# A change to a kernel

A Trainium2 kernel in raw Bass. Each change is traced through the code before it is run; then its result is given, and at the end why.

## The inputs

From the reference program:

~~~python
kernel_name = 'mk_adaln_d1_jaxref_r4_6dfda8'
~~~

The reference program's inputs, by name, type and shape:

~~~text
L0_attn_x: float32 [2, 2048, 256]
L0_attn_W_qkv: float32 [768, 256]
L0_attn_b_qkv: float32 [768]
L0_attn_W_out: float32 [256, 256]
L0_attn_b_out: float32 [256]
L0_ffn_W1: float32 [256, 1024]
L0_ffn_b1: float32 [1024]
L0_ffn_A1: float32 [3, 256, 8]
L0_ffn_B1: float32 [3, 8, 1024]
L0_ffn_R1: float32 [256, 3]
L0_ffn_W2: float32 [1024, 256]
L0_ffn_b2: float32 [256]
L0_ffn_A2: float32 [3, 1024, 8]
L0_ffn_B2: float32 [3, 8, 256]
L0_ffn_R2: float32 [1024, 3]
L0_c: float32 [2, 256]
L0_wmod: float32 [256, 1536]
~~~

## The kernel

This version passes the check below. Parts that the changes do not touch are left out, as marked.

~~~python
from contextlib import ExitStack
import concourse.bass as bass
from concourse import mybir
P = 128
F32 = mybir.dt.float32
F32R = mybir.dt.float32r
BF16 = mybir.dt.bfloat16
ALU = mybir.AluOpType
ACT = mybir.ActivationFunctionType
AX = mybir.AxisListType.X
B, S, D = 2, 2048, 256
NH, HD = 16, 16
FF = 1024
E, R = 3, 8
ER = E * R
ZC = ER + E
ZP = ZC + 1
LR = 96
KC, FC = D // P, FF // P
T = B * S
BLK = 512
TT = BLK // P
NBLK = T // BLK
# ... lines 24 to 27 left out
HG = NH // GH
NG = B * HG
NJ = S // BLK
STACK = 64
MROWS = 2
ROWS = STACK - MROWS
UNITS = [(g, J) for g in range(NG) for J in (range(NJ) if g % 2 == 0 else range(NJ - 1, -1, -1))]
NU = len(UNITS)
STEPS = [(u, t) for u, (g, J) in enumerate(UNITS) for t in range(4 * (J + 1))]
NS = len(STEPS)
FIRST = {u: min(n for n in range(NS) if STEPS[n][0] == u) for u in range(NU)}
LAST = {u: max(n for n in range(NS) if STEPS[n][0] == u) for u in range(NU)}
LAST_OF_G = {g: max(LAST[u] for u in range(NU) if UNITS[u][0] == g) for g in range(NG)}
# ... lines 41 to 45 left out
def diagonal(n):
    u, t = STEPS[n]
    return t >= 4 * UNITS[u][1]
def max_events():
    tiles = []
    for u, (g, J) in enumerate(UNITS):
        mine = [(u, r, (p,), cb, BLK, False) for r in range(4) for p in range(2) for cb in range(J)]
        for r in range(4):
            mine += [(u, r, ps, J, (r + 1) * P, True) for ps in (((0, 1),) if r < 2 else ((0,), (1,)))]
        tiles += [("max",) + m for m in mine]
    ends = {max(i for i, m in enumerate(tiles) if m[1] == u): u for u in range(NU)}
    events = []
    for i, m in enumerate(tiles):
        events.append(m)
        for lag, kind in ((4, "turn"), (3, "low"), (2, "high"), (1, "neg")):
            if i - lag in ends:
                events.append((kind, ends[i - lag]))
    for lag in range(1, 5):
        for k, kind in ((1, "neg"), (2, "high"), (3, "low"), (4, "turn")):
# ... lines 65 to 83 stand in the diff
def blocks_of(g):
# ... lines 85 to 99 stand in the diff
    return FIRST_LOAD[g] + PARTS * (max(blocks_of(g).index(j) for j in range(J + 1)) + 1) + 2
def slots():
    ready = [0]
    for e in range(NF):
        ready.append(ready[-1] + fill_work(e))
    at = [0]
    for n in range(NS):
        at.append(at[-1] + step_work(n))
    ends = {u: max(1, FIRST[u] - LEAD) for u in range(1, NU)}
    done = TURN_FILL[0] + 1 + 4
    out = [range(0, done)]
    for n in range(NS):
        pace = max([0] + [(ready[TURN_FILL[u] + 1] - ready[done]) / (at[ends[u]] - at[n])
                          for u in range(1, NU) if ends[u] > n])
        upto, first = ready[done] + pace * step_work(n), done
        while done < NF and ready[done + 1] <= upto + fill_work(done) / 2 and loaded_before(done) <= n:
            done += 1
        if n + 1 == NS:
# ... lines 118 to 125 stand in the diff
STORE_R = {g: min(NS, LAST_OF_G[g] + PV_LAG + 10) for g in range(NG)}
BLOCKS = [J for J in range(NJ)] + [NJ + J for J in range(NJ - 1, -1, -1)]
W_PIECES = 8
W_STEP, W_FROM = 6, 10
CLEARS = 16
def until(eng, sem, count):
    if count > 0:
        eng.wait_ge(sem, count)
def build_program(nc, x, cT, wmod, wqkvT, bqkv, bv, woutT, bout, w1, b1, ar1, bl1, w2, b2, ar2, bl2, out):
    qk_parts = nc.dram_tensor("qk_parts", [2, 2, D, T], F32, kind="Internal").ap()
    o_all = nc.dram_tensor("o_all", [B, HG, P, S], F32, kind="Internal").ap()
    rden_rows = nc.dram_tensor("rden_rows", [B, NJ, NH, BLK], F32, kind="Internal").ap()
    with ExitStack() as whole:
        def sem(name):
            return whole.enter_context(nc.semaphore(name))
        ps = whole.enter_context(nc.psum_tensor("ps", [P, 8, BLK], F32))
        base = (nc.sbuf_base + 31) // 32 * 32
        class Region:
            def __init__(self, start):
                self.at = start
            def __call__(self, name, shape, dt=F32):
                size = 2 if dt == BF16 else 4
                for n in shape[1:]:
                    size *= n
                t = nc.alloc_sbuf_tensor_at(name, shape, dt, offset=self.at)
                self.at += (size + 31) // 32 * 32
                return t
            def pair(self, name, shape):
                return tuple(self(f"{name}_{h}", shape, F32R) for h in ("hi", "lo"))
        keep = Region(base)
        wout_p = keep.pair("wout", [P, KC, D])
        ar1_p = keep.pair("ar1", [P, KC, ZP])
        bl1_s = keep("bl1_s", [LR, FF], F32R)
        bl2_s = keep("bl2_s", [LR, D], F32R)
        b1_sb = keep("b1_sb", [P, FC])
        gates = keep("gates", [P, 2, B, D])
# ... lines 162 to 164 left out
        ident = keep("ident", [P, P])
# ... lines 166 to 182 left out
        kst, qst = [stacks("kst0", [P, 2, S], F32R)], [stacks("qst0", [P, 2, S], F32R)]
# ... lines 184 to 204 left out
        parts = a("parts", [P, 2, 2, 2 * KC, BLK], F32R)
# ... lines 206 to 210 left out
        w1_p = w.pair("w1", [P, KC, FF])
        w2_p = w.pair("w2", [P, FC, D + ZP])
# ... lines 213 to 233 stand in the diff
        f = Region(bufs_at)
        HRING = 4
        hidf = f("hidf", [P, HRING, BLK])
        hid = f.pair("hid", [P, FC, BLK])
        gmax = f("gmax", [P, TT])
        gexp = f("gexp", [P, TT, E])
        gsum = f("gsum", [P, TT])
        zf = f("zf", [P, TT, ER])
        zg = f("zg", [P, 2, TT, LR])
        zgT1 = f("zgT1", [LR, 2, BLK], F32R)
        zgT2 = f("zgT2", [LR, BLK], F32R)
        hT2.append(f.pair("hT2_1", [P, KC, BLK]))
# ... lines 246 to 251 stand in the diff
        c_in, wmod_in, wqkv_in, bias_in = sem("c_in"), sem("wmod_in"), sem("wqkv_in"), sem("bias_in")
        small_in, pad_in, x_in = sem("small_in"), sem("pad_in"), [sem(f"x_in{q}") for q in range(2)]
        consts, tables, padded, exp_c, silu_done = sem("consts"), sem("tables"), sem("padded"), sem("exp_c"), sem("silu_done")
        setup, w_hi, w_lo = sem("setup"), sem("w_hi"), sem("w_lo")
        small_hi, small_lo = sem("small_hi"), sem("small_lo")
# ... lines 257 to 266 left out
        fill_done, max_red, neg_done, m_high, m_low = (
            sem("fill_done"), sem("max_red"), sem("neg_done"), sem("m_high"), sem("m_low"))
        m_in = [sem(f"m_in{q}") for q in range(2)]
        st_done, exp_done, pv_done, o_out = (
            sem("st_done"), sem("exp_done"), sem("pv_done"), sem("o_out"))
        o_stored = [sem(f"o_stored{q}") for q in range(2)]
        rden_done = sem("rden_done")
        rden_stored = [sem(f"rden_stored{q}") for q in range(2)]
# ... lines 275 to 281 stand in the diff
        (zg_set, o_norm, o_hi, o_lo, p_done, xbias_done, x1_done, x1b_done, var2, std2, xhat2_done, xT2,
         h2_out, h2_lo, z1_done, z1_sub, z1_exp, zg1_done, zg1_turned, zg1_copied, f1_done, f1_out, hid_lo_done,
# ... lines 284 to 290 left out
        T_BANK, V_BANK, QK_BANK, COL_BANK = 0, 2, 4, 7
        S_BANK, L_BANK, L_BUFS, O_BANK = 0, 4, 3, 7
        H_BANK, Y_BANK = 2, 4
# ... lines 294 to 310 left out
        def product(pe, out, lhs, rhs, chunks, start=True, stop=True):
            for k in range(chunks):
                for n, (i, j) in enumerate(PASSES):
                    last = pe.matmul(out, lhs(i, k), rhs(j, k), start=(start and k == 0 and n == 0),
                                     stop=(stop and k == chunks - 1 and n == len(PASSES) - 1))
            return last
# ... lines 317 to 340 left out
        with nc.Block() as block:
            @block.sync
            def _(sp):
# ... lines 344 to 412 left out
                def load_w(k):
                    until(sp, ffn_lo, 2 * k)
                    cols = slice(k % (W_PIECES // KC) * (KC * FF // W_PIECES), (k % (W_PIECES // KC) + 1) * (KC * FF // W_PIECES))
                    r0 = k // (W_PIECES // KC) * P
                    sp.dma_start(w1_in[:], w1[r0:r0 + P, cols]).then_inc(w_in, 16)
                    sp.dma_start(w2_in[:, 0:D], w2[k * P:(k + 1) * P, :]).then_inc(w_in, 16)
                    sp.dma_start(w2_in[:, D:D + ZC], ar2[k * P:(k + 1) * P, :]).then_inc(w_in, 16)
# ... lines 420 to 430 stand in the diff
                    sp.dma_start(xs2[:, q], xb_in[n]).then_inc(x2_in[q], 16)
                for n in range(NS):
# ... lines 433 to 460 left out
                for g in range(NG):
                    if STORE_R[g] == NS:
                        store_rden(g)
# ... lines 464 to 473 stand in the diff
                        load(i + 3)
# ... lines 475 to 477 left out
            def _(pool):
# ... lines 479 to 574 left out
                for n in range(NS):
                    if n % W_STEP == 5 and 0 <= n // W_STEP - W_FROM < W_PIECES:
                        split_w(n // W_STEP - W_FROM)
                    for g in range(NG - 2):
                        if n == LAST_OF_G[g] + PV_LAG + 2:
# ... lines 580 to 586 stand in the diff
                    pool.tensor_tensor(xs2[:, q], xs2[:, q], boutg[:, b:b + 1, :].broadcast_to((P, TT, D)),
                                       ALU.add).then_inc(xbias_done, 1)
# ... lines 589 to 592 left out
                def base_y(i):
                    q = i % 2
                    pool.wait_ge(y_gated, i + 1)
                    pool.wait_ge(x1b_done, i + 1)
# ... lines 597 to 607 stand in the diff
                pool.tensor_tensor(hT2[0][1][:], hf2[:], hT2[0][0][:].bitcast(F32), ALU.subtract).then_inc(h2_lo, 1)
# ... lines 609 to 618 left out
            def _(pe):
# ... lines 620 to 681 left out
                def mask_queries(bank, col):
                    for half in range(2):
                        for par in range(2):
                            rows = slice(par * STACK, (par + 1) * STACK)
# ... lines 686 to 688 left out
                def mask_keys(heads):
                    for half in range(2):
                        for n, h in heads:
                            rows = slice(h % 2 * STACK, (h % 2 + 1) * STACK)
                            last = pe.matmul(ps[:, L_BANK + (4 * n + h) % L_BUFS, 0:P], eye_h[rows, half, :],
# ... lines 694 to 709 stand in the diff
                                     ident[:]).then_inc(fill_done, 1)
                        return
# ... lines 712 to 731 stand in the diff
                        for par in range(2):
# ... lines 733 to 744 stand in the diff
                        g, J = UNITS[u]
# ... lines 746 to 749 left out
                        rows = slice(h % 2 * STACK, h % 2 * STACK + ROWS + MROWS)
# ... lines 751 to 758 left out
                def values(n, part=None):
# ... lines 760 to 776 left out
                    if part != 0:
                        last.then_inc(pv_done, 1)
                pe.wait_ge(h_out, NBLK * 2 * KC)
# ... lines 780 to 823 stand in the diff
                    pe.wait_ge(xhat2_done, i + 1)
                    for k in range(KC):
                        for t in range(TT):
                            last = pe.transpose(ps[:, T_BANK + k, t * P:(t + 1) * P],
# ... lines 828 to 852 stand in the diff
                    for e, (u, v, m) in enumerate(order):
                        if t == 0 and (u, v) != (0, 1):
# ... lines 855 to 862 stand in the diff
                    pe.wait_ge(zg2_copied, i + 1)
                    pe.wait_ge(y_gated, i + 1)
                    for t in range(TT):
# ... lines 866 to 882 stand in the diff
                            turn_gated(1, i - 1, zg2_done, zg2_turned)
# ... lines 884 to 901 left out
            def _(act):
# ... lines 903 to 942 left out
                def copy_out(u):
                    act.wait_ge(pv_done, LAST[u] + 1)
                    until(act, o_stored[u % 2], 16 * O_DMAS * (u // 2))
                    act.copy(o_sb[:, u % 2, :], ps[:, O_BANK, :]).then_inc(o_out, 1)
# ... lines 947 to 956 stand in the diff
                        i = 4 * n + h
                        act.wait_ge(st_done, i + 1)
                        act.activation(prob[:, n % P_BUFS, h, 0:width], ps[:, L_BANK + i % L_BUFS, 0:width],
# ... lines 960 to 970 stand in the diff
                        act.wait_ge(xT2, (i - 1) * KC + k + 1)
                        until(act, h2_lo, i)
# ... lines 973 to 1005 stand in the diff
                        if m == 5 and i + 1 < NBLK:
# ... lines 1007 to 1014 stand in the diff
                ready = Links(dve, setup)
# ... lines 1016 to 1019 left out
                def rescale(n):
# ... lines 1021 to 1089 left out
                def negative(u):
                    J = UNITS[u][1]
# ... lines 1092 to 1107 left out
                def invert(g):
                    for q in range(2):
                        dve.wait_ge(o_stored[q], 16 * O_DMAS * NJ // 2 * (g + 1))
# ... lines 1111 to 1119 stand in the diff
                                             gates[:, 0, b:b + 1, :].broadcast_to((P, TT, D)), ALU.mult)
                def add_x(i):
# ... lines 1122 to 1140 left out
                def front_modulate(e):
                    b = BLOCKS[0] // NJ
                    dve.wait_ge(fill_done, e + 1)
                    for k in range(KC):
                        last = dve.tensor_scalar(hf2[:, k, :], ps[:, S_BANK + 2 * (e % 2) + k, :],
                                                 mod[:, b, 2, k:k + 1], mod[:, b, 3, k:k + 1], ALU.mult, ALU.add)
# ... lines 1147 to 1152 stand in the diff
                        while INVERT[done] < SLOT_OF[FILL_OF[i]] - 1:
# ... lines 1154 to 1166 left out
                    if ev[0] == "rescale":
# ... lines 1168 to 1211 stand in the diff
                    dve.wait_ge(z2_done, i + 1)
# ... lines 1213 to 1216 left out
                def result(i):
# ... lines 1218 to 1222 left out
                    dve.tensor_tensor(y[:, q], y[:, q], y_low[:], ALU.add).then_inc(y_done, 1)
                attention_over(dve)
# ... lines 1225 to 1237 stand in the diff
                    if back:
                        result(i - 1)
# ... lines 1240 to 1255 left out
def kernel(**inputs):
# ... lines 1257 to 1272 left out
    for name in _NAMES:
        arr = np.ascontiguousarray(laid[name])
        arrays[f"in_{name}"] = arr
        args.append(nc.dram_tensor(f"in_{name}", arr.shape, mybir.dt.from_np(arr.dtype), kind="ExternalInput").ap())
# ... lines 1277 to 1280 left out
~~~

## The check

Each version is built for the chip and then run in the instruction-level simulator with its race detector on. The run must end, and the outputs must be finite and agree with the reference within bounds. A version can fail by a data race, a semaphore race, a deadlock, NaN or inf, wrong values, a read of memory that it has not written, or a refusal by the build. The simulator fills memory that was never written with NaN and refuses most reads of bytes that still belong to an earlier tile.

## Change 1, to the kernel above

~~~diff
--- before.py
+++ after.py
@@ -65,19 +65,14 @@
             if k >= lag and len(tiles) - 1 + lag - k in ends:
                 events.append((kind, ends[len(tiles) - 1 + lag - k]))
     return events
-def with_front(events):
-    def tile(u, k):
-        return [i for i, ev in enumerate(events) if ev[:2] == ("max", u)][k]
-    at = {tile(NU - 3, 17): ("project", 0), tile(NU - 2, 6): ("rescale", 0), tile(NU - 1, 0): ("turn_x", 0)}
-    return [x for i, ev in enumerate(events) for x in ([at[i]] if i in at else []) + [ev]]
-EVENTS = with_front(max_events())
-FILLS = [i for i, ev in enumerate(EVENTS) if ev[0] in ("max", "turn", "project", "turn_x")]
-FILL_OF = {i: e for e, i in enumerate(FILLS)}
+EARLY_H = 4
+FRONT = [(285, ("project", 0)), (290, ("rescale", 0)), (292, ("turn_x", 0)), (295, ("route", 0)), (297, ("weigh", 0)),
+         (299, ("gates", 0))] + [(302 + 4 * m, ("hidden", m)) for m in range(EARLY_H)]
+FRONT_FILLS = ("project", "turn_x", "route", "gates", "hidden")
+EVENTS = max_events()
+FILLS = [i for i, ev in enumerate(EVENTS) if ev[0] in ("max", "turn")]
 NF = len(FILLS)
-LAST_FILL = {u: max(e for e, i in enumerate(FILLS) if EVENTS[i][:2] == ("max", u)) for u in range(NU)}
 TURN_FILL = {u: next(e for e, i in enumerate(FILLS) if EVENTS[i] == ("turn", u)) for u in range(NU)}
-TURN_X_FILL = next(e for e, i in enumerate(FILLS) if EVENTS[i][0] == "turn_x")
-LOAD_FRONT, ROOT_FRONT = LAST_OF_G[NG - 3] + 22, FIRST[NU - 4] + 14
 LEAD = 3
 PART_DMAS, PARTS = 3, 4
 FIRST_LOAD = {1: 2} | {g: LAST_OF_G[g - 2] + 1 for g in range(2, NG)}
@@ -85,15 +80,11 @@
     return [J for h, J in UNITS if h == g]
 def fill_work(e):
     ev = EVENTS[FILLS[e]]
-    if ev[0] in ("project", "turn_x"):
-        return 4000 if ev[0] == "project" else 1100
     return 300 if ev[0] == "turn" else 2 * len(ev[3]) * ev[5] + 60
 def step_work(n):
     return BLK - skip_of(n) + 512
 def loaded_before(e):
     ev = EVENTS[FILLS[e]]
-    if ev[0] in ("project", "turn_x"):
-        return LAST_OF_G[NG - 2] + 4
     g, J = UNITS[ev[1]]
     if ev[0] == "turn" or g < 1:
         return 0
@@ -118,8 +109,35 @@
             done = NF
         out.append(range(first, done))
     return out
-ORDER = slots()
+def with_front(order):
+    slot_of = {FILLS[e]: s for s, es in enumerate(order) for e in es}
+    events, slots, todo = [], [], list(FRONT)
+    for i, ev in enumerate(EVENTS):
+        while i in slot_of and todo and todo[0][0] + 1 < slot_of[i]:
+            slots.append(todo[0][0] + 1)
+            events.append(todo.pop(0)[1])
+        slots.append(slot_of[i] if i in slot_of else None)
+        events.append(ev)
+    for n, ev in todo:
+        slots.append(n + 1)
+        events.append(ev)
+    return events, slots
+EVENTS, slots_of_events = with_front(slots())
+FILLS = [i for i, ev in enumerate(EVENTS) if ev[0] in ("max", "turn") + FRONT_FILLS]
+FILL_OF = {i: e for e, i in enumerate(FILLS)}
+NF = len(FILLS)
+ORDER = [[e for e, i in enumerate(FILLS) if slots_of_events[i] == s] for s in range(NS + 1)]
 SLOT_OF = {e: s for s, es in enumerate(ORDER) for e in es}
+LAST_FILL = {u: max(e for e, i in enumerate(FILLS) if EVENTS[i][:2] == ("max", u)) for u in range(NU)}
+TURN_FILL = {u: next(e for e, i in enumerate(FILLS) if EVENTS[i] == ("turn", u)) for u in range(NU)}
+FRONT_FILL = {EVENTS[i]: e for e, i in enumerate(FILLS) if EVENTS[i][0] in FRONT_FILLS}
+TURN_X_FILL = FRONT_FILL["turn_x", 0]
+LOAD_FRONT = LAST_OF_G[NG - 3] + 22
+ROOT_FRONT, GATE_FRONT = SLOT_OF[FRONT_FILL["project", 0]] + 3, SLOT_OF[FRONT_FILL["route", 0]] + 1
+HIDDEN_STEP = {SLOT_OF[FRONT_FILL["hidden", m]]: m for m in range(EARLY_H)}
+def pieces_of(es):
+    parts = {"project": TT, "route": TT, "turn_x": KC, "hidden": KC}
+    return [(e, k) for e in es for k in range(parts.get(EVENTS[FILLS[e]][0], 1))]
 STORE_M = {u: SLOT_OF[TURN_FILL[u]] for u in range(NU)}
 STORE_O = {u: min(NS, LAST[u] + PV_LAG + 2) for u in range(NU)}
 INVERT = {g: min(NS, LAST_OF_G[g] + PV_LAG + 8) for g in range(NG)}
@@ -213,21 +231,27 @@
         bufs_at = w.at
         kst.append(w("kst1", [P, 2, S], F32R))
         qst.append(w("qst1", [P, 2, S], F32R))
+        vw_at = w.at
         vw = w("vw", [P, 2, S // P, GH, 2 * HD])
         prob = w("prob", [P, P_BUFS, GH, BLK])
         o_sb = w("o_sb", [P, 2, BLK])
+        w_in_at = w.at
         w1_in = w("w1_in", [P, KC * FF // W_PIECES])
         w2_in = w("w2_in", [P, D + ZP])
         assert w.at <= nc.sbuf_usable_end, w.at
         room = Region(rest_at)("room", [P, 4, 2 * B * D])
         f = Region(v_at)
         xs2 = f("xs2", [P, 2, TT, D])
-        o_raw = f("o_raw", [P, 2, KC, BLK])
-        rd = f("rd", [P, 2, KC, BLK])
+        o_raw_at = f.at
+        o_raw = [f(f"o_raw{q}", [P, KC, BLK]) for q in range(2)]
+        rd_at = f.at
+        rd = [f(f"rd{q}", [P, KC, BLK]) for q in range(2)]
         oT = f.pair("oT", [P, KC, BLK])
         x1 = f("x1", [P, 2, TT, D])
         x1b = f("x1b", [P, 2, TT, D])
+        xhat2_at = f.at
         xhat2 = f("xhat2", [P, TT, D])
+        hf2_at = f.at
         hf2 = f("hf2", [P, KC, BLK])
         hT2 = [f.pair("hT2_0", [P, KC, BLK])]
         assert f.at <= rest_at
@@ -246,6 +270,22 @@
         y_low = f("y_low", [P, TT, D])
         y = f("y", [P, 2, TT, D])
         assert f.at <= nc.sbuf_usable_end, f.at
+        over = Region(vw_at)
+        hid_front = [over.pair(f"hid_{m}", [P, BLK]) for m in range(2)]
+        for m, at in ((2, o_raw_at), (3, rd_at)):
+            hid_front.append(Region(at).pair(f"hid_{m}", [P, BLK]))
+        zg_front = Region(xhat2_at)("zg_front", [P, TT, LR])
+        hidf_front = Region(hf2_at)("hidf_front", [P, KC, BLK])
+        over = Region(w_in_at)
+        zgT_front = over("zgT_front", [LR, BLK], F32R)
+        z_front = over("z_front", [P, TT, 32])
+        zf_front = over("zf_front", [P, TT, ER])
+        gexp_front = over("gexp_front", [P, TT, E])
+        gmax_front = over("gmax_front", [P, TT])
+        gsum_front = over("gsum_front", [P, TT])
+        assert over.at <= nc.sbuf_usable_end
+        def hid_at(i, m, h):
+            return hid_front[m][h][:] if i == 0 and m < EARLY_H else hid[h][:, m, :]
         xb_in = x.rearrange("(n t p) d -> n p t d", t=TT, p=P)
         out_b = out.rearrange("(n t p) d -> n p t d", t=TT, p=P)
         o_feat = o_all.rearrange("c g (h v r) t -> c v (g h) r t", v=2, r=HD)
@@ -275,7 +315,8 @@
         vw_set, v_wide = sem("vw_set"), sem("v_wide")
         w_in = sem("w_in")
         ffn_hi, ffn_lo, bound = sem("ffn_hi"), sem("ffn_lo"), sem("bound")
-        front_hi = sem("front_hi")
+        front_hi, front_sub, front_exp, front_zg, front_out = (
+            sem("front_hi"), sem("front_sub"), sem("front_exp"), sem("front_zg"), sem("front_out"))
         o_in = [sem(f"o_in{q}") for q in range(2)]
         x2_in = [sem(f"x2_in{q}") for q in range(2)]
         y_stored = [sem(f"y_stored{q}") for q in range(2)]
@@ -420,11 +461,13 @@
                 def load(i):
                     n, q = BLOCKS[i], i % 2
                     until(sp, o_lo, i - 1)
+                    if i == 2:
+                        sp.wait_ge(z2_done, 1)
                     for k in range(KC):
-                        sp.dma_start(o_raw[:, q, k, :],
+                        sp.dma_start(o_raw[q][:, k, :],
                                      o_feat[n // NJ, 0, k * 8:(k + 1) * 8, :,
                                             n % NJ * BLK:(n % NJ + 1) * BLK]).then_inc(o_in[q], 16)
-                        sp.dma_start(rd[:, q, k, :],
+                        sp.dma_start(rd[q][:, k, :],
                                      rden_rows[n // NJ, n % NJ, k * 8:(k + 1) * 8, :].unsqueeze(1)
                                      .broadcast_to((8, HD, BLK))).then_inc(o_in[q], 16)
                     until(sp, x1_done, i - 1)
@@ -464,10 +507,10 @@
                 def store(i):
                     sp.wait_ge(y_done, i + 1)
                     sp.dma_start(out_b[BLOCKS[i]], y[:, i % 2]).then_inc(y_stored[i % 2], 16)
-                load(2)
                 for q in range(2):
                     sp.wait_ge(o_stored[q], 16 * O_DMAS * NU // 2)
                     sp.wait_ge(rden_stored[q], 16 * NG // 2)
+                load(2)
                 for i in range(NBLK):
                     store(i)
                     if i + 3 < NBLK:
@@ -580,7 +623,7 @@
                             widen(g + 2)
                 def normalise_o(i):
                     pool.wait_ge(o_in[i % 2], (i // 2 + 1) * 16 * 2 * KC)
-                    pool.tensor_tensor(o_raw[:, i % 2], o_raw[:, i % 2], rd[:, i % 2], ALU.mult).then_inc(o_norm, 1)
+                    pool.tensor_tensor(o_raw[i % 2][:], o_raw[i % 2][:], rd[i % 2][:], ALU.mult).then_inc(o_norm, 1)
                 def biases(i):
                     q, b = i % 2, BLOCKS[i] // NJ
                     pool.wait_ge(x2_in[q], (i // 2 + 1) * 16)
@@ -597,11 +640,16 @@
                     pool.tensor_tensor(y[:, q], y[:, q], x1b[:, q], ALU.add).then_inc(y_based, 1)
                 normalise_o(0)
                 pool.wait_ge(o_norm, 1)
-                pool.tensor_copy(oT[0][:], o_raw[:, 0]).then_inc(o_hi, 1)
+                pool.tensor_copy(oT[0][:], o_raw[0][:]).then_inc(o_hi, 1)
                 pool.wait_ge(o_hi, 1)
-                pool.tensor_tensor(oT[1][:], o_raw[:, 0], oT[0][:].bitcast(F32), ALU.subtract).then_inc(o_lo, 1)
+                pool.tensor_tensor(oT[1][:], o_raw[0][:], oT[0][:].bitcast(F32), ALU.subtract).then_inc(o_lo, 1)
                 biases(0)
                 normalise_o(1)
+                pool.wait_ge(o_norm, 2)
+                pool.wait_ge(fill_done, FRONT_FILL["project", 0] + 1)
+                pool.tensor_copy(oT[0][:], o_raw[1][:]).then_inc(o_hi, 1)
+                pool.wait_ge(o_hi, 2)
+                pool.tensor_tensor(oT[1][:], o_raw[1][:], oT[0][:].bitcast(F32), ALU.subtract).then_inc(o_lo, 1)
                 pool.wait_ge(max_red, TURN_X_FILL + 1)
                 pool.tensor_copy(hT2[0][0][:], hf2[:]).then_inc(front_hi, 1)
                 pool.wait_ge(front_hi, 1)
@@ -694,16 +742,17 @@
                                              mask_kh[rows, half, :], start=False, stop=True, skip_group_check=True)
                             if half == 1:
                                 last.then_inc(st_done, 1)
-                def output(bank):
-                    for t in range(TT):
+                def output(bank, ts=range(TT)):
+                    for t in ts:
                         last = product(pe, ps[:, bank + t // 2, t % 2 * D:(t % 2 + 1) * D],
                                        lambda i, k: oT[i][:, k, t * P:(t + 1) * P],
                                        lambda i, k: wout_p[i][:, k, :], KC)
                     return last
-                def fill(e):
+                def fill(e, k):
                     ev = EVENTS[FILLS[e]]
                     bank = S_BANK + 2 * (e % 2)
-                    until(pe, max_red, e - 1)
+                    if k == 0:
+                        until(pe, max_red, e - 1)
                     if ev[0] == "turn":
                         pe.wait_ge(m_low, ev[1] + 1)
                         pe.transpose(ps[:, bank, 0:P], mparts[:].bitcast(F32),
@@ -712,20 +761,44 @@
                     if ev[0] == "project":
                         pe.wait_ge(o_lo, 1)
                         pe.wait_ge(small_lo, 4)
-                        output(bank).then_inc(fill_done, 1)
+                        last = output(bank, (k,))
+                        if k == TT - 1:
+                            last.then_inc(fill_done, 1)
                         return
                     if ev[0] == "turn_x":
                         pe.wait_ge(xhat2_done, 1)
-                        for k in range(KC):
-                            for t in range(TT):
-                                last = pe.transpose(ps[:, bank + k, t * P:(t + 1) * P],
-                                                    xhat2[:, t, k * P:(k + 1) * P], ident[:])
+                        for t in range(TT):
+                            last = pe.transpose(ps[:, bank + k, t * P:(t + 1) * P],
+                                                xhat2[:, t, k * P:(k + 1) * P], ident[:])
+                        if k == KC - 1:
+                            last.then_inc(fill_done, 1)
+                        return
+                    if ev[0] == "route":
+                        pe.wait_ge(h2_lo, 1)
+                        last = routed(0, bank, k)
+                        if k == TT - 1:
+                            last.then_inc(fill_done, 1)
+                        return
+                    if ev[0] == "gates":
+                        pe.wait_ge(front_zg, 1)
+                        for t in range(TT):
+                            last = pe.transpose(ps[0:LR, bank, t * P:(t + 1) * P], zg_front[:, t, :], ident[:])
                         last.then_inc(fill_done, 1)
+                        return
+                    if ev[0] == "hidden":
+                        m = ev[1]
+                        pe.wait_ge(max_red, FRONT_FILL["gates", 0] + 1)
+                        pe.wait_ge(ffn_lo, 2 * W_PIECES)
+                        product(pe, ps[:, bank, :], lambda v, c: w1_p[v][:, k, m * P:(m + 1) * P],
+                                lambda v, c: hT2[0][v][:, k, :], 1, start=(k == 0), stop=False)
+                        if k == KC - 1:
+                            pe.matmul(ps[:, bank, :], bl1_s[:, m * P:(m + 1) * P], zgT_front[:],
+                                      start=False, stop=True).then_inc(fill_done, 1)
                         return
                     _, u, r, pairs, cb, width, on_diagonal = ev
                     g, J = UNITS[u]
-                    q, k = qst[g % 2], kst[g % 2]
-                    if e == 0 or EVENTS[FILLS[e - 1]][0] == "turn" or EVENTS[FILLS[e - 1]][1] != u:
+                    q, keys = qst[g % 2], kst[g % 2]
+                    if e == 0 or EVENTS[FILLS[e - 1]][0] != "max" or EVENTS[FILLS[e - 1]][1] != u:
                         for j in range(J + 1):
                             pe.wait_ge(kq_in[g % 2][j], 16 * K_DMAS * (g // 2 + 1))
                     for at, p in enumerate(pairs):
@@ -733,12 +806,22 @@
                             rows = slice(par * STACK, par * STACK + ROWS)
                             last = pe.matmul(ps[:, bank + par, at * width:(at + 1) * width],
                                              q[rows, p, J * BLK + r * P:J * BLK + (r + 1) * P],
-                                             k[rows, p, cb * BLK:cb * BLK + width],
+                                             keys[rows, p, cb * BLK:cb * BLK + width],
                                              start=(at == 0), stop=True, skip_group_check=(at > 0))
                     if on_diagonal:
                         for at in range(len(pairs)):
                             last = mask_queries(bank, (at + 1) * width - P)
                     last.then_inc(fill_done, 1)
+                def routed(i, bank, t):
+                    return product(pe, ps[:, bank, t * 32:t * 32 + ZP],
+                                   lambda v, k: hT2[i % 2][v][:, k, t * P:(t + 1) * P],
+                                   lambda v, k: ar1_p[v][:, k, :], KC)
+                def hidden_front(m):
+                    pe.wait_ge(max_red, NF)
+                    product(pe, ps[:, H_BANK + m % 2, :], lambda v, k: w1_p[v][:, k, m * P:(m + 1) * P],
+                            lambda v, k: hT2[0][v][:, k, :], KC, stop=False)
+                    pe.matmul(ps[:, H_BANK + m % 2, :], bl1_s[:, m * P:(m + 1) * P], zgT_front[:],
+                              start=False, stop=True).then_inc(f1_done, 1)
                 def logits(*heads):
                     for n, h in heads:
                         u, t = STEPS[n]
@@ -780,44 +863,49 @@
                 pe.wait_ge(v_out, NBLK)
                 pe.wait_ge(tables, 12)
                 for e in ORDER[0]:
-                    fill(e)
+                    fill(e, 0)
                 pe.wait_ge(qk_lo, NBLK * 2 * KC)
                 for n in range(0, NS, 2):
-                    es = [*ORDER[1 + n], *ORDER[2 + n]]
+                    each = [pieces_of(ORDER[1 + n]), pieces_of(ORDER[2 + n])]
+                    both = each[0] + each[1]
                     u = STEPS[n][0]
-                    if not diagonal(n) and n > FIRST[u] and len(es) <= 4:
+                    if not diagonal(n) and n > FIRST[u] and len(both) <= 4:
                         logits((n, 0), (n, 1))
-                        for e in es[0:1]:
-                            fill(e)
+                        for piece in both[0:1]:
+                            fill(*piece)
                         logits((n, 2))
                         values(n - 2, 0)
                         logits((n, 3), (n + 1, 0))
-                        for e in es[1:2]:
-                            fill(e)
+                        for piece in both[1:2]:
+                            fill(*piece)
                         values(n - 2, 1)
                         logits((n + 1, 1))
-                        for e in es[2:3]:
-                            fill(e)
+                        for piece in both[2:3]:
+                            fill(*piece)
                         logits((n + 1, 2), (n + 1, 3))
                         values(n - 1)
-                        for e in es[3:]:
-                            fill(e)
+                        for piece in both[3:]:
+                            fill(*piece)
                     else:
                         for m in (n, n + 1):
+                            mine = each[m - n]
+                            cut = 1 if m + 1 in HIDDEN_STEP else 2
                             if m >= PV_LAG:
                                 values(m - PV_LAG)
                             logits((m, 0), (m, 1))
-                            for e in ORDER[1 + m][:2]:
-                                fill(e)
+                            for piece in mine[:cut]:
+                                fill(*piece)
                             logits((m, 2), (m, 3))
-                            for e in ORDER[1 + m][2:]:
-                                fill(e)
+                            for piece in mine[cut:]:
+                                fill(*piece)
+                hidden_front(EARLY_H)
                 values(NS - 2)
+                hidden_front(EARLY_H + 1)
                 values(NS - 1)
                 def project_out(i):
                     pe.wait_ge(o_hi, i + 1)
                     pe.wait_ge(o_lo, i + 1)
-                    until(pe, zg1_copied, i)
+                    until(pe, zg1_copied, i - 1)
                     until(pe, zg2_copied, i - 1)
                     output(T_BANK).then_inc(p_done, 1)
                 def turn_x(i):
@@ -828,25 +916,24 @@
                                                 xhat2[:, t, k * P:(k + 1) * P], ident[:])
                         last.then_inc(xT2, 1)
                 def route_in(i):
-                    until(pe, h2_out, i * 2 * KC)
+                    pe.wait_ge(h2_out, i * 2 * KC)
                     pe.wait_ge(h2_lo, i + 1)
                     for t in range(TT):
-                        last = product(pe, ps[:, T_BANK, t * 32:t * 32 + ZP],
-                                       lambda v, k: hT2[i % 2][v][:, k, t * P:(t + 1) * P],
-                                       lambda v, k: ar1_p[v][:, k, :], KC)
+                        last = routed(i, T_BANK, t)
                     last.then_inc(z1_done, 1)
                 def turn_gated(v, i, ready, turned):
-                    pe.wait_ge(ready, i + 1)
+                    pe.wait_ge(ready, i + v)
                     for t in range(TT):
                         last = pe.transpose(ps[0:LR, T_BANK + 1 - v, t * P:(t + 1) * P], zg[:, v, t, :],
                                             ident[:])
                     last.then_inc(turned, 1)
                 def hidden(i, m):
-                    until(pe, f1_out, i * 2 * FC + 2 * (m - 1) if m >= 2 else i * 2 * FC)
+                    pe.wait_ge(f1_out, i * 2 * FC + 2 * (m - 1) if m >= 2 else i * 2 * FC)
                     product(pe, ps[:, H_BANK + m % 2, :], lambda v, k: w1_p[v][:, k, m * P:(m + 1) * P],
                             lambda v, k: hT2[i % 2][v][:, k, :], KC, stop=False)
                 def hidden_low_rank(i, m):
-                    pe.matmul(ps[:, H_BANK + m % 2, :], bl1_s[:, m * P:(m + 1) * P], zgT1[:, i % 2, :],
+                    gated = zgT_front[:] if i == 0 else zgT1[:, i % 2, :]
+                    pe.matmul(ps[:, H_BANK + m % 2, :], bl1_s[:, m * P:(m + 1) * P], gated,
                               start=False, stop=True).then_inc(f1_done, 1)
                 def down(i, t):
                     order = [(0, v, m) for m in range(FC) for v in range(2)] + [(1, 0, m) for m in range(FC)]
@@ -855,8 +942,8 @@
                             if u == 0:
                                 pe.wait_ge(f1_out, i * 2 * FC + 2 * (m + 1))
                             else:
-                                pe.wait_ge(hid_lo_done, i * FC + m + 1)
-                        last = pe.matmul(ps[:, Y_BANK + t, 0:D + ZP], hid[u][:, m, t * P:(t + 1) * P],
+                                until(pe, hid_lo_done, i * FC + m + 1 - EARLY_H)
+                        last = pe.matmul(ps[:, Y_BANK + t, 0:D + ZP], hid_at(i, m, u)[:, t * P:(t + 1) * P],
                                          w2_p[v][:, m, :], start=(e == 0), stop=(e == len(order) - 1))
                     return last
                 def down_low_rank(i):
@@ -866,17 +953,19 @@
                         last = pe.matmul(ps[:, Y_BANK + t, 0:D], zgT2[:, t * P:(t + 1) * P], bl2_s[:],
                                          start=True, stop=True)
                     last.then_inc(y_psum, 1)
-                pe.wait_ge(small_lo, 4)
-                pe.wait_ge(ffn_lo, 2 * W_PIECES)
-                route_in(0)
+                project_out(1)
+                for m in range(EARLY_H + 2, FC):
+                    hidden(0, m)
+                    hidden_low_rank(0, m)
                 for i in range(NBLK):
-                    hidden(i, 0)
-                    turn_gated(0, i, zg1_done, zg1_turned)
-                    hidden(i, 1)
-                    pe.wait_ge(zg1_copied, i + 1)
-                    hidden_low_rank(i, 0)
-                    hidden_low_rank(i, 1)
-                    for m in range(2, FC):
+                    if i >= 1:
+                        hidden(i, 0)
+                        turn_gated(0, i, zg1_done, zg1_turned)
+                        hidden(i, 1)
+                        pe.wait_ge(zg1_copied, i)
+                        hidden_low_rank(i, 0)
+                        hidden_low_rank(i, 1)
+                    for m in range(2, FC if i >= 1 else 0):
                         hidden(i, m)
                         hidden_low_rank(i, m)
                         if m == 2 and i >= 1:
@@ -947,10 +1036,24 @@
                 def root2(i):
                     act.wait_ge(var2, i + 1)
                     act.activation(rstd2[:], mv2[:, :, 1], ACT.Sqrt, bias=eps[:]).then_inc(std2, 1)
+                def early_hidden_out(m, part):
+                    e = FRONT_FILL["hidden", m]
+                    act.wait_ge(fill_done, e + 1)
+                    if part == 0:
+                        if m >= 2:
+                            act.wait_ge(max_red, FRONT_FILL["hidden", m - 2] + 1)
+                        if m == 0:
+                            act.wait_ge(pv_done, LAST_OF_G[NG - 2] + 1)
+                    dst = hidf_front[:, m % 2, :] if part == 0 else hid_at(0, m, 0)
+                    act.activation(dst, ps[:, S_BANK + 2 * (e % 2), :], ACT.Relu,
+                                   bias=b1_sb[:, m:m + 1]).then_inc(f1_out, 1)
                 first_stage_over(act)
                 for n in range(NS):
                     if n == ROOT_FRONT:
                         root2(0)
+                    if n == GATE_FRONT:
+                        act.wait_ge(front_sub, 1)
+                        act.activation(gexp_front[:], gexp_front[:], ACT.Exp).then_inc(front_exp, 1)
                     width = BLK - skip_of(n)
                     until(act, pv_done, n - P_BUFS + 1)
                     for h in range(GH):
@@ -960,11 +1063,13 @@
                                        ACT.Exp).then_inc(exp_done, 1)
                         if h == 1 and n - PV_LAG in UNIT_AT_END:
                             copy_out(UNIT_AT_END[n - PV_LAG])
+                        if n in HIDDEN_STEP and h % 2 == 1:
+                            early_hidden_out(HIDDEN_STEP[n], h // 2)
                 copy_out(NU - 1)
                 def o_high(i):
                     act.wait_ge(o_norm, i + 1)
                     until(act, p_done, i - 1)
-                    act.copy(oT[0][:], o_raw[:, i % 2]).then_inc(o_hi, 1)
+                    act.copy(oT[0][:], o_raw[i % 2][:]).then_inc(o_hi, 1)
                 def modulate2(i):
                     b = BLOCKS[i] // NJ
                     for k in range(KC):
@@ -973,33 +1078,33 @@
                         for dst in (hf2[:, k, :], hT2[i % 2][0][:, k, :]):
                             act.activation(dst, ps[:, T_BANK + k, :], ACT.Identity, bias=mod[:, b, 3, k:k + 1],
                                            scale=mod[:, b, 2, k:k + 1]).then_inc(h2_out, 1)
-                def exponentials(i, sub, exp_done):
-                    act.wait_ge(sub, i + 1)
+                def exponentials(i, sub, exp_done, count):
+                    act.wait_ge(sub, i + count)
                     act.activation(gexp[:], gexp[:], ACT.Exp).then_inc(exp_done, 1)
                 def gated_in(i):
-                    act.wait_ge(zg1_turned, i + 1)
+                    act.wait_ge(zg1_turned, i)
                     act.copy(zgT1[:, i % 2, :], ps[0:LR, T_BANK + 1, :]).then_inc(zg1_copied, 1)
                 def gated_down(i):
                     act.wait_ge(zg2_turned, i + 1)
                     until(act, y_psum, i)
                     act.copy(zgT2[:], ps[0:LR, T_BANK, :]).then_inc(zg2_copied, 1)
                 def hidden_out(i, m):
-                    act.wait_ge(f1_done, i * FC + m + 1)
+                    act.wait_ge(f1_done, i * FC + m + 1 - EARLY_H)
                     if m == 0:
                         until(act, z2_done, i)
-                    until(act, hid_lo_done, i * FC + m - HRING + 1 if m >= HRING else i * FC)
-                    for dst in (hidf[:, m % HRING, :], hid[0][:, m, :]):
+                    until(act, hid_lo_done, (i * FC + m - HRING + 1 if m >= HRING else i * FC) - EARLY_H)
+                    for dst in (hidf[:, m % HRING, :], hid_at(i, m, 0)):
                         act.activation(dst, ps[:, H_BANK + m % 2, :], ACT.Relu,
                                        bias=b1_sb[:, m:m + 1]).then_inc(f1_out, 1)
                 attention_over(act)
-                exponentials(0, z1_sub, z1_exp)
                 for i in range(NBLK):
                     if i >= 1:
-                        exponentials(i - 1, z2_sub, z2_exp)
-                    if i + 1 < NBLK:
+                        exponentials(i - 1, z2_sub, z2_exp, 1)
+                    if 1 <= i < NBLK - 1:
                         o_high(i + 1)
-                    gated_in(i)
-                    for m in range(FC):
+                    if i >= 1:
+                        gated_in(i)
+                    for m in range(0 if i >= 1 else EARLY_H, FC):
                         hidden_out(i, m)
                         if m == 2 and i >= 1:
                             gated_down(i - 1)
@@ -1007,8 +1112,8 @@
                             root2(i + 1)
                     if i + 1 < NBLK:
                         modulate2(i + 1)
-                        exponentials(i + 1, z1_sub, z1_exp)
-                exponentials(NBLK - 1, z2_sub, z2_exp)
+                        exponentials(i + 1, z1_sub, z1_exp, 0)
+                exponentials(NBLK - 1, z2_sub, z2_exp, 1)
                 gated_down(NBLK - 1)
             @block.vector
             def _(dve):
@@ -1111,9 +1216,21 @@
                     until(dve, rden_stored[g % 2], 16 * (g // 2))
                     dve.reciprocal(rden[:, g % 2, :], den[:, g % 2, :]).then_inc(rden_done, 1)
                 link = Links(dve, dve3)
+                def weighed(z, gexp, gsum, zf, zg):
+                    link(dve.tensor_reduce(gsum[:], gexp[:], AX, ALU.add))
+                    link(dve.reciprocal(gsum[:], gsum[:]))
+                    link(dve.scalar_tensor_tensor(out=gexp[:], in0=gexp[:], scalar=1.0 / R,
+                                                  in1=gsum[:].unsqueeze(2).broadcast_to((P, TT, E)),
+                                                  op0=ALU.mult, op1=ALU.mult))
+                    link(dve.tensor_tensor(zf[:].rearrange("p t (e r) -> p t e r", r=R),
+                                           z[:, :, 0:ER].rearrange("p t (e r) -> p t e r", r=R),
+                                           gexp[:].unsqueeze(3).broadcast_to((P, TT, E, R)), ALU.mult))
+                    link(dve.tensor_copy(zg[:, :, 0:ER].bitcast(F32R), zf[:]), wait=False)
+                    link(dve.tensor_copy(zg[:, :, 32:32 + ER].bitcast(F32R), zf[:]))
+                    return dve.tensor_tensor(zg[:, :, 64:64 + ER].bitcast(F32R), zf[:], zg[:, :, 0:ER], ALU.subtract)
                 def low_o(i):
                     dve.wait_ge(o_hi, i + 1)
-                    dve.tensor_tensor(oT[1][:], o_raw[:, i % 2], oT[0][:].bitcast(F32), ALU.subtract).then_inc(o_lo, 1)
+                    dve.tensor_tensor(oT[1][:], o_raw[i % 2][:], oT[0][:].bitcast(F32), ALU.subtract).then_inc(o_lo, 1)
                 def gated(i, bank):
                     q, b = i % 2, BLOCKS[i] // NJ
                     return dve.tensor_tensor(x1[:, q], ps[:, bank:bank + 2, :].rearrange("p a (t d) -> p (a t) d", t=2),
@@ -1147,6 +1264,28 @@
                         if k < KC - 1:
                             link(last, wait=False)
                     last.then_inc(max_red, 1)
+                def front_route(e):
+                    dve.wait_ge(fill_done, e + 1)
+                    dve.wait_ge(ffn_lo, 2 * W_PIECES)
+                    dve.tensor_copy(z_front[:], ps[:, S_BANK + 2 * (e % 2), 0:TT * 32].rearrange(
+                        "p (t c) -> p t c", c=32)).then_inc(max_red, 1)
+                    dve.wait_ge(max_red, e + 1)
+                    lv = z_front[:, :, ER:ZC]
+                    link(dve.tensor_reduce(gmax_front[:], lv, AX, ALU.max))
+                    dve.tensor_tensor(gexp_front[:], lv, gmax_front[:].unsqueeze(2).broadcast_to((P, TT, E)),
+                                      ALU.subtract).then_inc(front_sub, 1)
+                def front_weigh():
+                    dve.wait_ge(fill_done, TURN_X_FILL + 1)
+                    link(dve.memset(zg_front[:], 0.0))
+                    dve.wait_ge(front_exp, 1)
+                    weighed(z_front, gexp_front, gsum_front, zf_front, zg_front[:]).then_inc(front_zg, 1)
+                def front_gates(e):
+                    dve.wait_ge(fill_done, e + 1)
+                    dve.tensor_copy(zgT_front[:], ps[0:LR, S_BANK + 2 * (e % 2), :]).then_inc(max_red, 1)
+                def front_hidden(e, m):
+                    dve.wait_ge(f1_out, 2 * m + 2)
+                    dve.tensor_tensor(hid_at(0, m, 1), hidf_front[:, m % 2, :], hid_at(0, m, 0).bitcast(F32),
+                                      ALU.subtract).then_inc(max_red, 1)
                 done = 0
                 for i, ev in enumerate(EVENTS):
                     if ev[0] == "max":
@@ -1168,44 +1307,42 @@
                         standardise_x1(0)
                     if ev[0] == "turn_x":
                         front_modulate(FILL_OF[i])
+                    if ev[0] == "route":
+                        front_route(FILL_OF[i])
+                    if ev[0] == "weigh":
+                        front_weigh()
+                    if ev[0] == "gates":
+                        front_gates(FILL_OF[i])
+                    if ev[0] == "hidden":
+                        front_hidden(FILL_OF[i], ev[1])
                 for g in range(done, NG):
                     invert(g)
                 def low2(i):
                     dve.wait_ge(h2_out, i * 2 * KC)
                     dve.tensor_tensor(hT2[i % 2][1][:], hf2[:], hT2[i % 2][0][:].bitcast(F32),
                                       ALU.subtract).then_inc(h2_lo, 1)
-                def route(v, z, i, done, sub, exp_done, zg_done):
+                def route(v, z, i, done, sub, exp_done, zg_done, count):
                     lv = z[:, :, ER:ZC]
-                    dve.wait_ge(done, i + 1)
+                    dve.wait_ge(done, i + count)
                     link(dve.tensor_reduce(gmax[:], lv, AX, ALU.max))
                     dve.tensor_tensor(gexp[:], lv, gmax[:].unsqueeze(2).broadcast_to((P, TT, E)),
                                       ALU.subtract).then_inc(sub, 1)
-                    dve.wait_ge(exp_done, i + 1)
-                    link(dve.tensor_reduce(gsum[:], gexp[:], AX, ALU.add))
-                    link(dve.reciprocal(gsum[:], gsum[:]))
-                    link(dve.scalar_tensor_tensor(out=gexp[:], in0=gexp[:], scalar=1.0 / R,
-                                                  in1=gsum[:].unsqueeze(2).broadcast_to((P, TT, E)),
-                                                  op0=ALU.mult, op1=ALU.mult))
-                    link(dve.tensor_tensor(zf[:].rearrange("p t (e r) -> p t e r", r=R),
-                                           z[:, :, 0:ER].rearrange("p t (e r) -> p t e r", r=R),
-                                           gexp[:].unsqueeze(3).broadcast_to((P, TT, E, R)), ALU.mult))
-                    highs = [zg[:, v, :, r0:r0 + ER].bitcast(F32R) for r0 in (0, 32)]
-                    for hi in highs:
-                        link(dve.tensor_copy(hi, zf[:]), wait=(hi is highs[1]))
-                    dve.tensor_tensor(zg[:, v, :, 64:64 + ER].bitcast(F32R), zf[:], zg[:, v, :, 0:ER],
-                                      ALU.subtract).then_inc(zg_done, 1)
+                    dve.wait_ge(exp_done, i + count)
+                    weighed(z, gexp, gsum, zf, zg[:, v]).then_inc(zg_done, 1)
                 def route_in(i):
-                    until(dve, zg1_turned, i)
+                    until(dve, zg1_turned, i - 1)
                     route(0, ps[:, T_BANK, 0:TT * 32].rearrange("p (t c) -> p t c", c=32), i,
-                          z1_done, z1_sub, z1_exp, zg1_done)
+                          z1_done, z1_sub, z1_exp, zg1_done, 0)
                 def route_hidden(i):
                     until(dve, zg2_turned, i)
-                    route(1, ps[:, Y_BANK:Y_BANK + TT, D:D + ZP], i, z2_done, z2_sub, z2_exp, zg2_done)
+                    route(1, ps[:, Y_BANK:Y_BANK + TT, D:D + ZP], i, z2_done, z2_sub, z2_exp, zg2_done, 1)
                 def hid_low(i, m):
+                    if i == 0 and m < EARLY_H:
+                        return
                     dve.wait_ge(f1_out, i * 2 * FC + 2 * m + 2)
                     if m == 0:
                         until(dve, z2_done, i)
-                    dve.tensor_tensor(hid[1][:, m, :], hidf[:, m % HRING, :], hid[0][:, m, :].bitcast(F32),
+                    dve.tensor_tensor(hid_at(i, m, 1), hidf[:, m % HRING, :], hid_at(i, m, 0).bitcast(F32),
                                       ALU.subtract).then_inc(hid_lo_done, 1)
                 def gate_y(i):
                     q, b = i % 2, BLOCKS[i] // NJ
@@ -1225,13 +1362,12 @@
                 dve.wait_ge(bound, 11)
                 dve.memset(zg[:], 0.0).then_inc(zg_set, 1)
                 dve.wait_ge(zg_set, 1)
-                route_in(0)
                 for i in range(NBLK):
                     front, back = i + 1 < NBLK, i >= 1
                     if back:
                         route_hidden(i - 1)
                         gate_y(i - 1)
-                    if front:
+                    if front and back:
                         low_o(i + 1)
                     for m in range(4):
                         hid_low(i, m)
~~~

### Trace

1. The hunks in order.
- Events: `with_front` is rebuilt with fixed front slots 285 to 314; new events are route, weigh, gates and hidden, with `EARLY_H = 4`.
- Work and load tables: the front cases go. `ORDER`, `SLOT_OF`, `FRONT_FILL`, `GATE_FRONT`, `HIDDEN_STEP` and `pieces_of` are built after merging.
- SBUF: `o_raw` and `rd` become lists. New overlays are `hid_front` (at `vw_at`, `o_raw_at`, `rd_at`), `zg_front` (at `xhat2_at`), `hidf_front` (at `hf2_at`), and `zgT_front` and others at `w_in_at`. `hid_at` chooses between them.
- Semaphores: `front_sub`, `front_exp`, `front_zg`, `front_out`.
- SP: `load(2)` waits for `z2_done` and moves behind the store waits.
- Pool: block 1's `oT` split is added.
- PE: fills are cut into pieces; `routed` and `hidden_front` are new; block 0's route and first hidden tiles leave the tail; counts shift by one block or by `EARLY_H`.
- ACT: `early_hidden_out`, the front exponential, shifted counts.
- DVE: `weighed`, the front handlers, `hid_low` skipping four tiles.

2. Schedule. GH is 4, since `o_all` has 128 = h * 2 * 16 rows. So NG = 8, each group has 4+8+12+16 = 40 steps, and NS = 320. Hidden events get slots 303, 307, 311 and 315, all at most NS. PE issues slot 303 during step 302; ACT handles `HIDDEN_STEP` at n = 303 with `act.wait_ge(fill_done, e + 1)`. No future step is needed, so no cycle appears here.

3. Do the cut fills keep the bank protocol? `until(pe, max_red, e - 1)` runs at k == 0, which frees the bank of fill e-2. For a hidden fill, DVE increments `max_red` only after `dve.wait_ge(f1_out, 2 * m + 2)`, that is after both ACT reads of the bank. The bank closes.

4. Block 1's `oT` on Pool: `pool.wait_ge(fill_done, FRONT_FILL["project", 0] + 1)` precedes the overwrite, so the front projection has read block 0. `project_out(1)` waits for `o_hi` and `o_lo` at 2. `o_high` starts at block 2 and `until(act, p_done, 1)` is met by `project_out(1)`, the first increment of `p_done`. Counts agree.

5. Shifted counts. `z1_done`, `zg1_done` and `zg1_turned` now start at block 1, and waits use i + 0. `f1_done` has four increments for block 0, from m = 4..7: `i * FC + m + 1 - EARLY_H` gives 1 at m = 4. `f1_out` still gets 16 for block 0: 8 early and 8 later. `hid_lo_done` gets 4 for block 0, and `down` waits for m - 3 there. At i = 0, m = 7 that is 4. Agreement throughout.

6. Small overlays. `zg_front` over `xhat2`: the memset waits for `fill_done` of turn_x, after the transposes have read it. `hidf_front` over `hf2`: the route fill waits for `h2_lo` 1, after Pool read `hf2`, and hidden fills follow it. The `w_in` overlays total 2048+512+384+64+32+32 = 3072 bytes, beyond the 1024+1152 of `w1_in` and `w2_in`, yet the assert bounds them; the first write waits for `ffn_lo` at 16, and the later gate write follows on DVE. These close.

7. `hid_front[2]` and `[3]`: a pair [P, BLK] is 2 * 2048 = 4096 bytes, exactly `o_raw[0]` and `rd[0]`. Refilling waits for `sp.wait_ge(z2_done, 1)`, the end of block 0's down product. This closes.

8. `hid_front[0]` and `[1]` stand on `vw`. Slot 0 of `vw` is 16*4*32*4 = 8192 bytes, the two pairs together are 8192. Even groups use it, the last being group 6; ACT waits `pv_done, LAST_OF_G[NG - 2] + 1`. The old tenant is safe. Is a new tenant also there? Offsets from `bufs_at`: `kst1` and `qst1` are 2*2048*4 = 16384 each, so `vw_at` = 32768. The tail region starts at the same `bufs_at`: `hidf` takes 4*2048 = 8192, `hid` hi 8192 to 24576, `hid` lo 24576 to 40960. Tile m of lo sits at 24576 + 2048*m, so lo tiles 4, 5, 6 and 7 sit at 32768, 34816, 36864 and 38912.

9. Those are exactly `hid_front[0]` hi, `hid_front[0]` lo, `hid_front[1]` hi and `hid_front[1]` lo. All sizes are multiples of 32, so rounding does not shift either region.

10. Who writes lo 4 to 7 while block 0's early tiles are alive? `hid_low(0, 4)` does not return early; `hid_at(0, 4, 1)` is `hid[1][:, 4, :]`. DVE waits only for `f1_out` at 2*4+2 = 10 and then writes 32768 onwards. The reader is `down(0, t)`, which takes `hid_at(i, m, u)[:, t * P:(t + 1) * P]` with m = 0 for all four t.

11. Does anything hold the DVE write until those reads are over? No: `down(0, 0)` itself needs `until(pe, hid_lo_done, i * FC + m + 1 - EARLY_H)`, which is 1 at m = 4, so the write must come before t = 0 ends. In t = 0 the read of `hid_front[0]` hi comes first in `order`, behind only `f1_out` 2. Nothing printed orders that read against the DVE write on the same bytes. For t = 1 to 3 the early hi tile has certainly become the low part of tile 4, so the product is wrong as well.

12. The tail of the PE and DVE loops (lines 884 to 901 and 1240 to 1255) is left out. A wait there might put all the DVE writes before `down(0, 0)`; that would turn the race into reads of overwritten bytes. It cannot put the writes after the reads, by step 11.

13. Remaining places: `load(2)` behind `z2_done` 1 waits for the end of block 0's down product, which needs no block 2 data. `Relu`, `Exp` and copies from PSUM use legal engines; Pool touches no PSUM. No other fault shows.

14. Forecast: the overlap of `hid_front[0..1]` with lo tiles 4 to 7 breaks every schedule. The race detector should meet the unordered DVE write and PE read first.

Verdict before the run: it fails with a data race (chance of passing: 4 in 100).

### Result

The version failed with a data race.

~~~text
RaceCondition: Single-core race (core 0)
WRITE(hid_lo_129) without proper synchronization with prior op READ(hid_0_hi_141) which is PE instruction #6762, but this WRITE is only synchronized with PE instructions through #6746.
Prior Instruction I-11025 :  PE Matmult out=[dt.float32@ps_set+2048:[[4096, 128], [1, 284]]] in=[dt.float32r@w2_lo_105_set:[[2272, 128], [1, 284]], dt.float32r@hid_0_hi_141_set:[[512, 128], [1, 128]]] start_tensor_calc=False stop_tensor_calc=False tile_size=(128, 128) tile_position=(0, 0) 
Current Instruction I-18309 : DVE TensorTensor wait:S[s4_f1_out]>=10 out=[dt.float32r@hid_lo_129_set+2048:[[4096, 128], [1, 512]]] in=[dt.float32@hidf_127_set:[[2048, 128], [1, 512]], dt.float32@hid_hi_128_set+2048:[[4096, 128], [1, 512]]] op=AluOpType.subtract  update:S[s4_hid_lo_done]++1
~~~

## Trying a fix

Steps 8 to 11 found it: `hid_lo_129` tile 4 (DVE write I-18309, `s4_f1_out` >= 10) covers `hid_0_hi_141`, which PE #6762 reads. Low tiles 4 to 7 need other bytes in block 0; low tiles 0 to 3 stand unused there.

~~~diff
--- before.py
+++ after.py
@@ -286,5 +286,7 @@
         assert over.at <= nc.sbuf_usable_end
         def hid_at(i, m, h):
-            return hid_front[m][h][:] if i == 0 and m < EARLY_H else hid[h][:, m, :]
+            if i == 0 and m < EARLY_H:
+                return hid_front[m][h][:]
+            return hid[h][:, m - EARLY_H if i == 0 and h == 1 else m, :]
         xb_in = x.rearrange("(n t p) d -> n p t d", t=TT, p=P)
         out_b = out.rearrange("(n t p) d -> n p t d", t=TT, p=P)
~~~

Block 0's late low parts move to 24576..32768, inside `qst1`, whose last reads precede `hidden_front(4)` and so `f1_out` 10. Writer and reader both use `hid_at`, and block 1 waits for `z2_done` 1 before reusing any of it. No count or space total changes. The remaining risk is a second fault in the tail, perhaps in left-out lines around `load(2)`, that the first race hid; a pass is more likely than not. Chance of passing: 82 in 100.

The patched version passed the check.

The run confirms that the reported race is gone and that no second fault stood behind it in the simulator; the patched version was not run on a chip. The patch cures the fault: block 0's late low parts get bytes that none of block 0's other hidden tiles uses, and `hid_low` and `down` both find them through `hid_at`. It adds no wait and takes back no part of the change. That `z2_done` 1 comes after block 0's last read of these bytes rests on left-out PE lines; the pass agrees with it.

## Why change 1 failed

The rule, from the code: overlaid bytes must not be rewritten before their last read. The guard on `vw` looked only at its old tenant. Before the change every hidden tile of block 0 had its own place in `hid`, and the tail reached `vw`'s bytes only after attention was done. On the same bytes a chip would multiply wrong data too (not run).

The trace in hindsight. The forecast was right; steps 8 to 11 decided it. One label in step 1 is false: "fixed front slots 285 to 314". The `FRONT` numbers become slots by `slots.append(todo[0][0] + 1)`, so the slots run from 286 to 315, as step 2 in effect uses. Step 8's "Even groups use it" rests on left-out lines, without effect on the finding. Step 11's "behind only `f1_out` 2" counts `down`'s own wait alone: `hidden(0, 7)`, earlier on PE, has already waited for `f1_out` 12, so the DVE write may come before that read as well as after it. The result settles step 12's doubt: no left-out wait orders the reported pair. Step 11's wrong values for t = 1 to 3 follow from the code but were not run. Step 13's "No other fault shows" agrees with the pass of the patched version.

To carry over. When buffers are overlaid early on a region that a later phase lays out again, compare byte ranges with the later tenants too, and check that each later write to shared bytes is ordered after the early buffer's last read. Where that reader itself waits on the write, no wait can give this order, and the two need different bytes.
